# A change to a kernel

A Trainium2 kernel in Tile. Each change is traced through the code before it is run; then its result is given, and at the end why.

## The inputs

From the reference program:

~~~python
kernel_name = 'mk_prb_d2_jaxref_r4_862a79'
~~~

The reference program's inputs, by name, type and shape:

~~~text
L0_attn_x: float32 [2, 2048, 256]
L0_attn_Wqa: float32 [256, 64]
L0_attn_Wqb: float32 [64, 256]
L0_attn_Wkva: float32 [256, 32]
L0_attn_Wkvb: float32 [32, 128]
L0_attn_Wout: float32 [256, 256]
L0_attn_bout: float32 [256]
L0_ffn_Wg: float32 [256, 8]
L0_ffn_W_in: float32 [8, 256, 1024]
L0_ffn_W_out: float32 [8, 512, 256]
L1_attn_key_param: float32 [1, 32, 256]
L1_attn_Wq: float32 [256, 256]
L1_attn_bq: float32 [256]
L1_attn_Wk: float32 [256, 256]
L1_attn_bk: float32 [256]
L1_attn_Wv: float32 [256, 256]
L1_attn_bv: float32 [256]
L1_attn_Wo: float32 [256, 256]
L1_attn_bo: float32 [256]
L1_ffn_gate_w: float32 [8, 256]
L1_ffn_lb_bias: float32 [8]
L1_ffn_expert_gate_w: float32 [8, 128, 256]
L1_ffn_expert_up_w: float32 [8, 128, 256]
L1_ffn_expert_down_w: float32 [8, 256, 128]
L1_ffn_shared_gate_w: float32 [256, 256]
L1_ffn_shared_up_w: float32 [256, 256]
L1_ffn_shared_down_w: float32 [256, 256]
~~~

## The kernel

This version passes the check below. Parts that the changes do not touch are left out, as marked.

~~~python
from contextlib import ExitStack
from itertools import cycle
import numpy as np
import concourse.bass as bass
import concourse.bass_types as bass_types
import concourse.tile as tile
from concourse import mybir
from concourse.masks import make_identity
from concourse._compat import with_exitstack
F32 = mybir.dt.float32
I32 = mybir.dt.int32
F32R = mybir.dt.float32r
# ... lines 13 to 15 left out
AX = mybir.AxisListType
PSUM = bass.MemoryType.PSUM
DRAM = bass.MemoryType.DRAM
B, S, E = 2, 2048, 256
NT = B * S
P = 128
NTILE = NT // P
NE = 8
# ... lines 24 to 29 stand in the diff
C_TRI, C_UP, C_REV, C_BASE, C_INVK, C_BLK, C_BLK4, C_KB, C_END = 0, 128, 256, 264, 272, 304, 336, 340, 341
def merge(a, b):
# ... lines 32 to 34 left out
    keyed.sort(key=lambda z: z[:2])
    return [f for _, _, f in keyed]
class Plan:
# ... lines 38 to 43 left out
    def ring(self, n):
        self.rings.append([n, []])
        return self.rings[-1]
    def hold(self, ring):
        h = Plan.Hold()
        h.ring, h.users = ring, []
        return h
    def add(self, eng, ns, f, after=(), new=(), use=(), lag=0, rank=0):
        t = Plan.Task()
        t.eng, t.ns, t.f, t.after, t.new, t.lag, t.rank = eng, ns, f, list(after), list(new), lag, rank
        t.next, t.end, t.way = [], None, 0
        for h in list(new) + list(use):
# ... lines 56 to 62 stand in the diff
            for u in t.after:
                u.next.append(t)
        for t in reversed(self.tasks):
            t.way = t.ns + t.lag + max([u.way for u in t.next], default=0)
        free = {}
        ready = [t for t in self.tasks if t.left == 0]
        def start(t):
            s = max(free.get(t.eng, 0), t.ready)
            seen = {}
            for h in t.new:
                n, held = h.ring
                k = len(held) + seen.get(id(held), 0) - n
                seen[id(held)] = seen.get(id(held), 0) + 1
                if k >= 0:
                    for u in held[k].users:
                        if u.end is None:
                            return None
                        s = max(s, u.end)
            return s
        total = 0
# ... lines 83 to 93 stand in the diff
            for u in t.next:
                u.left -= 1
                u.ready = max(u.ready, t.end)
                if u.left == 0:
                    ready.append(u)
        assert all(t.end is not None for t in self.tasks)
class Pinned:
    def __init__(self, tc, eng):
        self.tc, self.eng = tc, eng
# ... lines 103 to 105 left out
def bc(ap, axis, shape):
    return ap.unsqueeze(axis).broadcast_to(shape)
# ... lines 108 to 115 left out
):
    nc = tc.nc
# ... lines 118 to 128 stand in the diff
    A.dma_start(wa_sb[:, :, 0:96], wa.rearrange("(c p) m -> p c m", p=P))
    A.dma_start(wa_sb[:, :, 96:96 + NE], wg.rearrange("(c p) m -> p c m", p=P))
# ... lines 131 to 139 left out
    G.memset(ones, 1.0)
    ident_bf = keep.tile([P, P], BF16, name="ident_bf")
    G.tensor_copy(ident_bf, ident)
    tri_bf = keep.tile([P, P], BF16, name="tri_bf")
    G.tensor_copy(tri_bf, tri)
# ... lines 145 to 151 stand in the diff
        def stats(i):
            if i == 0:
                st["st"] = pool.tile([P, 4, 6], F32, tag="st", name="st")
                st["mv"] = pool.tile([P, 4, 2], F32, tag="mv", name="mv")
            pin(V.bn_stats(st["st"][:, i], xs[:, i]))
# ... lines 157 to 172 left out
        def norm(i):
# ... lines 174 to 178 left out
        key = pool.tile([P, n, NE], F32, tag="key", name="key")
# ... lines 180 to 186 left out
    def top2_steps(p, p2, key, kmx, oh, val, n, pin=lambda ins: ins):
# ... lines 188 to 207 left out
    with ExitStack() as actx:
        attw = actx.enter_context(tc.tile_pool(name="attw", bufs=1))
        vap = actx.enter_context(tc.tile_pool(name="vap", bufs=2))
        atp = actx.enter_context(tc.tile_pool(name="atp", bufs=2))
        esp = actx.enter_context(tc.tile_pool(name="esp", bufs=4))
        xgp = actx.enter_context(tc.tile_pool(name="xgp", bufs=2))
        ps2 = actx.enter_context(tc.tile_pool(name="ps2", bufs=2, space=PSUM))
        pssc = actx.enter_context(tc.tile_pool(name="pssc", bufs=3, space=PSUM))
        psav = actx.enter_context(tc.tile_pool(name="psav", bufs=1, space=PSUM))
        low = attw.tile([96 + NE, NT], F32, name="low")
        wq16 = attw.tile([64, 2, 16, 16], F32, name="wq16")
# ... lines 219 to 225 stand in the diff
        NKS, NQS, NES, NXG = 5, 4, 4, 2
        ksl = [attw.tile([P, 4, 512], F32R, name=f"ks{i}") for i in range(NKS)]
        qsl = [attw.tile([P, 4, 512], F32R, name=f"q{i}") for i in range(NQS)]
        qd = [dram.tile([P, 4, 512], F32, name=f"qd{i}") for i in range(16)]
        kd = [dram.tile([64, 4, 512], F32, name=f"kd{i}") for i in range(8)]
        def pin(ins):
            return tc.keep_in_program_order(ins)
# ... lines 233 to 236 left out
        def sdma(*args):
            pin(SP.dma_start(*args))
# ... lines 239 to 244 stand in the diff
            V.tensor_tensor(onecol[:, g:g + 1], ident[:, r0:r0 + 1], ident[:, r0 + 1:r0 + 2], ALU.add)
        def clean_q(i):
            pin(G.memset(qsl[i].bitcast(F32), 0.0))
        def clean_k(i):
            for g in range(4):
                pin(A.activation(ksl[i][:, g].rearrange("p (a n) -> p a n", n=P), bc(ones, 1, [P, 4, P]), AF.Copy,
                                 scale=onecol[:, g:g + 1]))
        st = [{} for _ in range(8)]
        cs16 = {}
        def load_tables(blk):
            cs16[blk] = xgp.tile([P, 2, 512], F32, tag="xt", name="cs16")
# ... lines 256 to 258 left out
            ps = ps2.tile([P, 2, 512], F32, tag="ps2", name="cs128")
# ... lines 260 to 262 left out
        def fetch(grp):
            st[grp]["x"] = xgp.tile([P, 4, E], F32, tag="xg", name="xg")
            for i in range(0, 4, 2):
                eng = A if grp == 0 and i else SP
                pin(eng.dma_start(st[grp]["x"][:, i:i + 2], xv[:, 4 * grp + i:4 * grp + i + 2]))
        def normed(grp):
            tp = ps2.tile([P, 2, 512], F32, tag="ps2", name="tp")
# ... lines 270 to 275 left out
            ps = ps2.tile([P, 512], F32, tag="ps2", name="lw")
# ... lines 277 to 280 left out
            tp = ps2.tile([P, 4, NE], F32, tag="ps2", name="tpl")
# ... lines 282 to 286 left out
            ps = ps2.tile([P, 2, 512], F32, tag="ps2", name="pab")
# ... lines 288 to 311 left out
            pv = ps2.tile([P, 4, 4, 16], F32, tag="ps2", name="pv")
# ... lines 313 to 345 left out
                sc = ps2.tile([P, 2, 512], F32, tag="ps2", name="s1")
# ... lines 347 to 368 left out
            tp = ps2.tile([8, 512], F32, tag="ps2", name="mtT")
# ... lines 370 to 377 left out
        ess, avs, t3s, t3cs, rcs, atts, xos = {}, {}, {}, {}, {}, {}, {}
# ... lines 379 to 414 left out
                    atts[j // 4] = atp.tile([P, 2, 512], F32, tag="att", name="att")
# ... lines 416 to 422 left out
            po = ps2.tile([P, 2, E], F32, tag="ps2", name="po")
# ... lines 424 to 431 left out
        NK = 2 * NTILE
# ... lines 433 to 453 left out
            ps = ps2.tile([P, 2, NK * NE], F32, tag="ps2", name="before")
# ... lines 455 to 459 left out
        def route_place():
            ohf = rt["a"][:, 0].rearrange("p (k e) -> p k e", e=NE)
            tot, cum, before = rt["a"][:, 1], rt["b"][:, 0], rt["b"][:, 1]
            ke = lambda v: v.rearrange("p (k e) -> p k e", e=NE)
# ... lines 464 to 474 left out
            def slots():
# ... lines 476 to 482 left out
            def gates():
                pin(V.tensor_tensor(gate_sb, rt["val"], kp.rearrange("p (k t) -> p k t", k=2), ALU.mult))
                pin(V.tensor_tensor(mx, gate_sb[:, 0], gate_sb[:, 1], ALU.add))
                pin(V.tensor_scalar(mx, mx, 1e-9, None, ALU.max))
                pin(V.reciprocal(rs, mx))
# ... lines 488 to 507 stand in the diff
        order = ([0, 1, 4, 2, 5, 3, 6, 7] + blk(0, 2) + pairs(blk(0, 3), blk(1, 0))
                 + blk(1, 1) + blk(1, 2) + blk(1, 3))
        nch = lambda j: 4 * (j // 4 % 4) + 4
        INF = 10 ** 9
        HOP, SWITCH, ISSUE, LAND = 150, 190, 620, 2300
# ... lines 513 to 515 left out
        def on(eng, dur, ready=0):
            T[eng] = max(T[eng], ready) + dur
            return T[eng] + HOP
# ... lines 519 to 522 left out
        def later(eng, dur, ready, f, then=None, rank=1):
            jobs.append([rank, len(jobs) + model["n"], eng, dur, ready, f, then])
            model["n"] += 1
        def flush():
            now, done = T["PE"], False
            for job in sorted(jobs, key=lambda z: z[:2]):
                rank, _, eng, dur, ready, f, then = job
# ... lines 530 to 542 left out
        def ring(n):
            return [0] * n
        free2, free_sc, free_es = ring(2), ring(3), ring(NES)
        xg, xt = ring(NXG), ring(NXG)
        def take(r):
            r.append(None)
            return len(r) - 1
# ... lines 550 to 556 left out
        at = {}
# ... lines 558 to 580 left out
                def go(k, t):
                    if k == len(steps):
                        at["x", grp] = t
                    else:
                        later("G" if k == 5 else "V", costs[k], t, steps[k], lambda t: go(k + 1, t if 3 < k < 6 else t - HOP))
# ... lines 586 to 621 left out
            later("G", 1270, free2[-1], lambda: pin(G.tensor_tensor(box["tt"][:, 0], box["tt"][:, 0], box["tt"][:, 1], ALU.add)),
                  summed)
# ... lines 624 to 645 left out
        waiting = {}
# ... lines 647 to 655 left out
        def q_loads():
            while at["q_next"] < len(order):
                s = at["q_next"]
                j = order[s]
                if j not in waiting or (s >= NQS and when("done", order[s - NQS]) == INF):
                    return
                t = max(waiting[j], 0 if s < NQS else when("done", order[s - NQS]))
# ... lines 663 to 682 left out
            def go(k, t):
                if k == len(steps):
                    at["choose"] = t
                    count()
                else:
                    later("V", costs[k], t, steps[k], lambda t: go(k + 1, t - HOP + (600 if k == 0 else 0)))
# ... lines 689 to 739 left out
        def refetches():
            for bq in list(fetched_out):
                if can(xg, NXG) <= T["PE"] and "routed" in at:
                    i = take(xg)
                    fetched_out.pop(bq)
                    def landed(t, bq=bq, i=i):
                        later("G", 2500, t, lambda: add_bias(bq), lambda t: at.update({("xo", bq): t, ("xoi", bq): i}))
                    later("S", ISSUE, T["PE"], lambda bq=bq: refetch(bq), landed)
        projects = []
        def p_project(bq, i0):
# ... lines 750 to 755 stand in the diff
            if "routed" not in at or at["routed"] > T["PE"] or scat["ti"] == NTILE:
                return
            now = T["PE"]
            while scat["loaded"] < min(NTILE, scat["ti"] + 3):
# ... lines 760 to 765 left out
            else:
                j, c, _ = scs[i]
# ... lines 768 to 771 left out
            if scat["normed"] < ti:
                if when("row", ti) <= now:
                    scat["normed"] = ti
                    norm_row(ti)
# ... lines 776 to 782 stand in the diff
                    scat["k"], scat["ti"] = 0, ti + 1
        def scores_at(now):
# ... lines 785 to 819 left out
        def do_values():
# ... lines 821 to 823 left out
            ready = max(when("es", j, c, 0), when("es", j, c, 1), at.get("av", 0) if c == 0 else 0, when("v", j // 16, c // 4))
            t = pe("av", 40 + 790 * width(j, c) // 512, ready)
            for k in range(2):
# ... lines 827 to 832 stand in the diff
                def scaled(t):
                    if j % 2:
                        later("V", 710, t, lambda: normalize(j, 2), lambda t: j % 4 == 3 and projects.append(
# ... lines 836 to 862 left out
        def candidates():
# ... lines 864 to 867 left out
                yield t - now + sw("sc") - (150 if T["A"] < now + 300 else 0), t, do_scores
            if pos["av"] < len(avq):
# ... lines 870 to 875 stand in the diff
                yield t - now + sw("f") - 400, t, do_flip
            if pos["u"] < len(units):
# ... lines 878 to 887 left out
            if projects:
# ... lines 889 to 891 left out
                def go():
                    if i0:
                        projects.pop(0)
                    else:
                        projects[0][1] = 2
                    p_project(bq, i0)
                yield t - now + late, t, go
        for i in range(3):
            clean_q(i)
# ... lines 901 to 915 stand in the diff
            keys_back()
            scatter()
            flush()
            cand = [z for z in candidates() if z[1] < INF]
# ... lines 920 to 930 left out
    x_sb = ctx.enter_context(tc.tile_pool(name="xp", bufs=1)).tile([P, NTILE, E], F32, name="x_sb")
    l1w = ctx.enter_context(tc.tile_pool(name="l1w", bufs=1))
# ... lines 933 to 940 left out
    lb_sb = l1w.tile([P, NE], F32, name="lb_sb")
    mctx = ctx.enter_context(ExitStack())
    moew = mctx.enter_context(tc.tile_pool(name="moew", bufs=2, side="right"))
    def next_expert(e):
# ... lines 945 to 960 stand in the diff
            v = v.rearrange("p (a b c) -> p a b c", a=shape[1], b=shape[2])
        return v
# ... lines 963 to 975 left out
    A.dma_start(lb_sb, lb)
    with tc.tile_pool(name="moe", bufs=2) as mp, tc.tile_pool(name="moeh", bufs=3) as hp, \
# ... lines 978 to 989 stand in the diff
                for dc in range(2):
                    tp = mtp.tile([P, 512], F32, tag="tp", name="tp")
                    for i in range(m):
                        PE.transpose(tp[:, P * i:P * i + P], rows[:, c0 + i, P * dc:P * dc + P], ident)
# ... lines 994 to 997 left out
            if e + 1 < NE:
                rows = load_rows(e + 1)
# ... lines 1000 to 1004 left out
            for s0 in (0, 512, 1024):
                n = min(512, CAP - s0)
                hT = mp.tile([P, 4, 512], F32, tag="hT", name="hT")
                for f in range(4):
# ... lines 1009 to 1014 left out
                    ge = hp.tile([P, 512], F32, tag="ge", name="ge")
                    A.activation(ge[:, :n], pa[:, :n], AF.Gelu)
                    V.tensor_tensor(hT[:, f, :n], ge[:, :n], pg[:, :n], ALU.mult)
                for i in range(n // P):
# ... lines 1019 to 1028 stand in the diff
    cctx.close()
    l1x = ctx.enter_context(tc.tile_pool(name="l1x", bufs=1))
    fg_sb = l1x.tile([P, 2, 2, P], F32, name="fg_sb")
    fu_sb = l1x.tile([P, 2, 2, P], F32, name="fu_sb")
    fd_sb = l1x.tile([P, 2, E], F32, name="fd_sb")
    SP.dma_start(fg_sb, fg[:, :, NE:NE + 2])
    SP.dma_start(fu_sb, fu[:, :, NE:NE + 2])
# ... lines 1036 to 1042 stand in the diff
        NK = 2 * NTILE
        NG = NT // 512
        NZ = 3
        head = lc.tile([P, H1, NPAT], F32, name="head")
        G.memset(head, 1.0)
        G.memset(head[:, :, 0:1], 0.0)
        bias = fold_tile(P, 512)
# ... lines 1050 to 1070 left out
        for cc in range(2):
            shp = [P, H1, NPAT]
            blk = cst_sb[:, C_BLK + H1 * cc:C_BLK + H1 * cc + H1]
# ... lines 1074 to 1081 left out
        ps = lps.tile([P, H1, NPAT], F32, tag="tp", bufs=2, name="big")
# ... lines 1083 to 1088 left out
        ps = lps.tile([P, H1, 16], F32, tag="tp", bufs=2, name="big")
        for ic in range(2):
            PE.matmul(ps, lhsT=keysR[:, ic], rhs=sq["wv"][:, ic], start=ic == 0, stop=False)
        PE.matmul(ps, lhsT=ones[0:1], rhs=bv_sb, start=False, stop=True)
        blk4 = cst_sb[:, C_BLK4:C_BLK4 + 4]
        for i in range(4):
            V.tensor_scalar(vbd[:, :, i], ps, blk4[:, i:i + 1], None, ALU.mult)
        plan = Plan()
# ... lines 1097 to 1135 stand in the diff
                pV.tensor_scalar(rstd.bitcast(I32), t.bitcast(I32), -1, 0x5f3759df, ALU.mult, ALU.add)
                for _ in range(3):
                    pV.scalar_tensor_tensor(t, rstd, -0.5, rstd, ALU.mult, ALU.mult)
                    pV.tensor_tensor(t, t, v, ALU.mult)
                    pV.scalar_tensor_tensor(rstd, t, 1.5, rstd, ALU.add, ALU.mult)
                pV.scalar_tensor_tensor(nmr, mv[:, :, 0], -1.0, rstd, ALU.mult, ALU.mult)
            roots_ = add("V", 2200, roots, stats)
# ... lines 1143 to 1150 stand in the diff
                hold, st = plan.hold(r_tp), {}
                def flip(dc=dc, st=st):
                    st["tp"] = psum("tp")
# ... lines 1154 to 1171 left out
        summed = {ti: [] for ti in range(NTILE)}
        def activate(after, hold, st, first, ps="ps", tag="h", new=(), use=()):
            hs = plan.hold(r_si)
# ... lines 1175 to 1180 left out
            a = add("A", 610, silu, after, new=[hs], use=hold[:1])
            return add("V", 690, mult, [a], new=new, use=[hs] + hold[1:] + list(use))
        def shared(blk):
# ... lines 1184 to 1195 stand in the diff
                st["acc"] = psum("acc")
                for e in range(2):
                    for i in range(4):
                        pPE.matmul(st["acc"][:, i], lhsT=st["h", e][:, P * i:P * i + P], rhs=fd_sb[:, e],
                                   start=e == 0 and i % 2 == 0, stop=e == 1 and i % 2 == 1)
# ... lines 1201 to 1215 stand in the diff
            room = zbuf[NZ - 1].rearrange("p h i s -> p (h i s)")
            oh = room[:, 0:512].rearrange("p (k t e) -> p k t e", k=2, e=NE)
            tot, cum = (room[:, 512 * i:512 * i + 512].rearrange("p (e k) -> p e k", e=NE) for i in (1, 2))
            sg, key2 = (room[:, 1536 + 256 * i:1792 + 256 * i].rearrange("p (t e) -> p t e", e=NE) for i in range(2))
            cmp = lc.tile([P, NW, NE], F32, name="cmp")
            key = cmp[:, 0:NTILE]
# ... lines 1222 to 1226 left out
            mean = lc.tile([P, NE], F32, name="mean1")
            pcol = lc.tile([P, 1], F32, name="pcol")
            iota = lc.tile([P, NW], F32, name="iota")
            slotf = lc.tile([P, NK], F32, name="slotf")
            ke = lambda v: v.rearrange("p e k -> p (e k)").rearrange("p (k e) -> p k e", e=NE)
            ohk = oh.rearrange("p k t e -> p (k t) e")
# ... lines 1233 to 1246 left out
                pV.tensor_copy(tot, st["ps"][:, 1].rearrange("p (k e) -> p e k", e=NE))
# ... lines 1248 to 1258 left out
            def slots():
                pV.tensor_tensor(ke(tot), st["ps"][:, 0].rearrange("p (k e) -> p k e", e=NE),
                                 cum.rearrange("p e k -> p k e"), ALU.add)
# ... lines 1262 to 1264 left out
            def stretches():
                end = small[:, 1]
# ... lines 1267 to 1279 left out
            def totals():
                st["tt"] = psum("po")
                pPE.matmul(st["tt"][:, 0:2 * NE], lhsT=ones, rhs=sums.rearrange("p v e -> p (v e)"), start=True, stop=True)
            def means():
                tt = st["tt"][:, 0:2 * NE].rearrange("p (v e) -> p v e", v=2)
# ... lines 1285 to 1292 stand in the diff
            nn = add("V", 400, numbers_, [p], use=[hold])
            t = add("A", 1900, scores, list(logged))
# ... lines 1295 to 1297 left out
            p = add("PE", 1800, counts, [t], new=[hold])
            t = add("V", 6000, running, [p], use=[hold])
            t = placed["slots"] = add("V", 2700, slots, [t], use=[hold])
            placed["which"] = add("V", 1700, stretches, [t, nn])
# ... lines 1302 to 1317 stand in the diff
            hw, hr, hx, st = plan.hold(r_w), plan.hold(r_rows), plan.hold(r_xg), {}
            loads = []
            for v in range(2):
                def fetch(v=v):
                    if v == 0:
# ... lines 1323 to 1334 stand in the diff
                def flip(dc=dc, s2=s2):
                    s2["tp"] = psum("tp")
                    for i in range(4):
                        pPE.transpose(s2["tp"][:, P * i:P * i + P], st["rows"][:, i, P * dc:P * dc + P], ident)
# ... lines 1339 to 1345 left out
            def hidden():
                st["ps"] = [psum("gu") for _ in range(2)]
                for z, p_ in enumerate(st["ps"]):
                    for v in range(2):
                        for dc in range(2):
                            pPE.matmul(p_[:, 256 * v:256 * v + 256], lhsT=st["w"][:, v, E * z + P * dc:E * z + P * dc + P],
                                       rhs=st["xg"][:, dc, 256 * v:256 * v + 256], start=dc == 0, stop=dc == 1)
# ... lines 1353 to 1355 left out
            hold, hy = plan.hold(r_acc), plan.hold(r_ys)
            def down():
                st["acc"] = psum("acc")
                for i in range(4):
# ... lines 1360 to 1380 stand in the diff
            for i in range(4):
                hold, st = plan.hold(r_pz), {}
                def go(i=i, st=st):
                    pz = st["pz"] = psum("pz")
                    for dc in range(2):
                        xi = xT[:, dc, b * S:b * S + S].rearrange("p (m i) -> p i m", i=16)[:, 4 * c + i]
                        pPE.matmul(pz, lhsT=xi, rhs=WK[:, dc], start=dc == 0, stop=False)
                    pPE.matmul(pz, lhsT=row3, rhs=bqK, start=False, stop=True)
# ... lines 1389 to 1393 left out
        def sparsemax(b, c, after):
# ... lines 1395 to 1412 left out
                    def copy(k=k, w=w, views=views):
                        cv, nv = views()
                        ce, ne = (v.rearrange("p n (x k) -> p n x k", k=k)[:, :, 0::2 * w // k - 1] for v in (cv, nv))
                        pA.copy(ne, ce)
# ... lines 1417 to 1453 left out
        flipped, weighed, projected = {}, {}, {0: [], 1: []}
# ... lines 1455 to 1479 left out
        def project(b, h):
            st, hold = {}, plan.hold(r_po)
            def go():
                po = st["po"] = psum("po")[:, 0:E]
                for cc in range(2):
                    pPE.matmul(po, lhsT=oT[:, cc, h], rhs=wo_sb[:, cc], start=cc == 0, stop=False)
                pPE.matmul(po, lhsT=row3, rhs=bo3, start=False, stop=True)
# ... lines 1487 to 1491 left out
        def store(blk):
            def go():
                pS.dma_start(out.rearrange("(t p) d -> p t d", p=P)[:, 4 * blk:4 * blk + 4], x_sb[:, 4 * blk:4 * blk + 4])
            add("S", 700, go, sum((summed[4 * blk + i] for i in range(4)), []), lag=2500)
        for grp in range(NG):
            prepare(grp)
        for blk in range(NG):
# ... lines 1499 to 1520 stand in the diff
    ang = np.outer(np.arange(S, dtype=f), inv).astype(f)
    cos, sin = np.zeros((4, 32, S), f), np.zeros((4, 32, S), f)
# ... lines 1523 to 1555 left out
    rows = lambda w: w.transpose(2, 0, 1).reshape(2, P, -1, P).transpose(1, 0, 2, 3)
# ... lines 1557 to 1571 left out
def kernel(**inputs):
# ... lines 1573 to 1577 left out
    for name, a in _layout(_np, {k: _np.asarray(v) for k, v in inputs.items()}).items():
        a = _np.ascontiguousarray(a)
        arrays[f"in_{name}_dram"] = a
        args[name] = nc.dram_tensor(f"in_{name}_dram", a.shape, mybir.dt.from_np(a.dtype), kind="ExternalInput").ap()
    args["out"] = nc.dram_tensor("out_0_dram", (NT, E), F32, kind="ExternalOutput").ap()
# ... lines 1583 to 1586 left out
~~~

## The check

Each version is built for the chip and then run in the instruction-level simulator with its race detector on. The run must end, and the outputs must be finite and agree with the reference within bounds. A version can fail by a data race, a semaphore race, a deadlock, NaN or inf, wrong values, a read of memory that it has not written, or a refusal by the build. The simulator fills memory that was never written with NaN and refuses most reads of bytes that still belong to an earlier tile. Tile gives a tile its slot at its first write; tiles of one tag take their slots in the order in which the code first writes them, while other ready work may be reordered; a deadlock over slots is found when the kernel is built. The race detector takes semaphore waits and drains, with what follows from them, as order. Queue order serves between TensorE's matmuls and transposes, except in the row-tile case below; on another engine it does not order a compute instruction's write after an earlier compute instruction's read, whatever the distance. It also counts as data races, when nothing orders them, two engines on one PSUM bank and 32-partition quadrant, reads included; two matmuls from different row tiles of one tiling mode into one bank and quadrant; and two Pool instructions in which different Q7 cores both read or both write the same 16 partitions, the cores being counted from each operand's start partition. A wait on an engine's compute instruction covers its earlier compute instructions. Most reads of SBUF or PSUM bytes last written under another tensor's name are refused, padding included.

## Change 1, to the kernel above

~~~diff
--- before.py
+++ after.py
@@ -24,6 +24,7 @@
 CAP = 1280
 NSLOT = NE * CAP
 FF = 512
+ROW = E + 2
 NW = NSLOT // 256
 H1, NPAT = 16, 32
 EPS = 1e-5
@@ -56,7 +57,7 @@
             h.users.append(t)
         self.tasks.append(t)
         return t
-    def write(self):
+    def write(self, until=0, slow=1):
         near = 60
         for t in self.tasks:
             t.left, t.ready = len(t.after), 0
@@ -83,11 +84,13 @@
         while ready:
             cand = [(s, t) for t in ready for s in [start(t)] if s is not None]
             s0, t0 = min(cand, key=lambda z: z[0])
-            s, t = max((z for z in cand if z[1].eng == t0.eng and z[0] <= s0 + near), key=lambda z: (-z[1].rank, z[1].way))
+            soon = s0 + 0.4 * t0.ns
+            s, t = max((z for z in cand if z[1].eng == t0.eng and z[0] <= (soon if z[1].rank < t0.rank else s0 + near)), key=lambda z: (-z[1].rank, z[1].way))
             for h in t.new:
                 h.ring[1].append(h)
-            t.at, t.end = s, s + t.ns + t.lag
-            free[t.eng] = s + t.ns
+            ns = t.ns * (slow if t.eng == "PE" and s < until else 1)
+            t.at, t.end = s, s + ns + t.lag
+            free[t.eng] = s + ns
             total = max(total, t.end)
             t.f()
             ready.remove(t)
@@ -118,11 +121,11 @@
     V, A, G, PE, SP = nc.vector, nc.scalar, nc.gpsimd, nc.tensor, nc.sync
     keep = ctx.enter_context(tc.tile_pool(name="keep", bufs=1))
     dram = ctx.enter_context(tc.tile_pool(name="dram", bufs=1, space=DRAM))
-    buf = dram.tile([NSLOT, E], F32, name="buf")
-    oe = dram.tile([NSLOT + P, E], F32, name="oe")
+    buf = dram.tile([NSLOT, ROW], F32, name="buf")
+    oe = dram.tile([2 * NT, E], F32, name="oe")
     x1 = dram.tile([NT, E], F32, name="x1")
     wall = dram.tile([NE * P, 3 * E], F32, name="wall")
-    y1 = dram.tile([NSLOT, E], F32, name="y1")
+    buf1 = dram.tile([NSLOT, E + 1], F32, name="buf1")
     xv = x.rearrange("(t p) d -> p t d", p=P)
     wa_sb = keep.tile([P, 2, 96 + NE], F32, name="wa_sb")
     cst_sb = keep.tile([P, C_END], F32, name="cst_sb")
@@ -145,7 +148,8 @@
     mean_sb = keep.tile([P, NTILE], F32, name="mean_sb")
     rstd_sb = keep.tile([P, NTILE], F32, name="rstd_sb")
     idx_sb = keep.tile([P, 2, NTILE], I32, name="idx_sb")
-    gate_sb = keep.tile([P, 2, NTILE], F32, name="gate_sb")
+    meta = keep.tile([P, 2, NTILE, 2], F32, name="meta")
+    gate_sb = meta[:, :, :, 1]
     def layernorm_steps(pool, xs, mean, rstd, tiles, pin=lambda ins: ins, newton=None):
         N = newton or V
         st = {}
@@ -219,7 +223,7 @@
         wkv16 = attw.tile([96, 12, 16], F32, name="wkv16")
         wout_sb = attw.tile([P, 2, E], F32, name="wout_sb")
         bout_sb = attw.tile([P, E], F32, name="bout_sb")
-        zero = attw.tile([P, E], F32, name="zero")
+        zero = attw.tile([P, ROW], F32, name="zero")
         lgs = attw.tile([P, NTILE, NE], F32, name="lgs")
         sel16 = attw.tile([16, 8, 16], F32, name="sel16")
         onecol = attw.tile([P, 4], F32, name="onecol")
@@ -239,6 +243,9 @@
         SP.dma_start(wkv16[64:96, 0:8], wkvb[:, 0:256].rearrange("k (v c) -> k v c", c=32)[..., 0:16])
         SP.dma_start(wkv16[64:96, 8:12], wkvb[:, 256:320].rearrange("k (g c) -> k g c", c=16))
         SP.dma_start(wq16, wqb.rearrange("k v t (g c) -> k v (t g) c", g=4)[..., 0:16])
+        number = attw.tile([P, 2, NTILE], I32, name="number")
+        G.iota(number, pattern=[[NT, 2], [P, NTILE]], base=0, channel_multiplier=1)
+        G.tensor_copy(meta[:, :, :, 0], number)
         V.tensor_copy(sel16, bc(ident[0:16, 0:16], 1, [16, 8, 16]))
         for g in range(4):
             r0 = 64 - 64 * (g % 2) + 2 * (g // 2)
@@ -488,20 +495,25 @@
                 pin(V.tensor_tensor(gate_sb, gate_sb, bc(rs, 1, [P, 2, NTILE]), ALU.mult))
             return [running, place, slots, gates]
         def clear(i):
-            sdma(buf[1024 * i:1024 * i + 1024].rearrange("(p a) d -> p a d", a=8), bc(zero, 1, [P, 8, E]))
+            for b, n in ((buf, ROW), (buf1, E + 1)):
+                sdma(b[1024 * i:1024 * i + 1024].rearrange("(p a) d -> p a d", a=8), bc(zero[:, 0:n], 1, [P, 8, n]))
+            if i < NT // 512:
+                sdma(oe[1024 * i:1024 * i + 1024].rearrange("(p a) d -> p a d", a=8), bc(zero[:, 0:E], 1, [P, 8, E]))
         def load_out_weights():
             for g in range(4):
                 for i in range(2):
                     sdma(wout_sb[32 * g + 16 * i:32 * g + 16 * i + 16], wout[32 * g:32 * g + 16, i:4:2])
             sdma(bout_sb, bout.broadcast_to([P, E]))
         xss = {}
+        ways = bass_types.dram_disjoint_views(buf[:], 4)
         def load_row(ti):
-            xss[ti] = atp.tile([P, E], F32, tag="xs", bufs=3, name="xs")
-            sdma(xss[ti], xv[:, ti])
+            xss[ti] = atp.tile([P, ROW], F32, tag="xs", bufs=3, name="xs")
+            sdma(xss[ti][:, 0:E], xv[:, ti])
         def norm_row(ti):
-            pin(G.tensor_scalar(xss[ti], xss[ti], mean_sb[:, ti:ti + 1], rstd_sb[:, ti:ti + 1], ALU.subtract, ALU.mult))
+            pin(G.tensor_scalar(xss[ti][:, 0:E], xss[ti][:, 0:E], mean_sb[:, ti:ti + 1], rstd_sb[:, ti:ti + 1], ALU.subtract, ALU.mult))
         def dispatch(ti, k):
-            pin(G.indirect_dma_start(buf[:], bass.IndirectOffsetOnAxis(ap=idx_sb[:, k, ti:ti + 1], axis=0),
+            pin(G.tensor_copy(xss[ti][:, E:ROW], meta[:, k, ti]))
+            pin(G.indirect_dma_start(ways[(2 * ti + k) % 4], bass.IndirectOffsetOnAxis(ap=idx_sb[:, k, ti:ti + 1], axis=0),
                                      xss[ti], None, bounds_check=NSLOT - 1, oob_is_err=False))
         blk = lambda b, qb: [16 * b + 4 * qb + t for t in range(4)]
         pairs = lambda u, v: [j for uv in zip(u, v) for j in uv]
@@ -750,6 +762,7 @@
             t = use2(1720, "p", 0, lambda: project(bq, i0))
             free2.append(on("V", 700, t))
             if i0 == 2:
+                at["atts"] -= 1
                 later("S", ISSUE, free2[-1], lambda: store_sum(bq), lambda t: give(xg, at["xoi", bq], t - LAND))
         scat = {"ti": 0, "loaded": 0, "next": 0, "normed": -1, "k": 0}
         def scatter():
@@ -776,7 +789,7 @@
                     scat["ok"] = on("G", 1230)
             elif now >= max(scat["next"], scat["ok"]):
                 dispatch(ti, scat["k"])
-                on("G", 1050)
+                on("G", 1250)
                 scat["next"] = now + 5200
                 scat["k"] += 1
                 if scat["k"] == 2:
@@ -827,6 +840,7 @@
                 give(free_es, NES + 2 * n + k, t)
             pos["av"] += 1
             if c == nch(j) - 1:
+                at["atts"] = at.get("atts", 0) + (j % 4 == 1)
                 normalize(j, 0)
                 at["av"] = on("V", 710, t)
                 e = on("V", 250)
@@ -870,6 +884,8 @@
                 j, c = avq[pos["av"]]
                 t = max(now, when("es", j, c, 0), when("es", j, c, 1), at.get("av", 0) if c == 0 else 0,
                         when("v", j // 16, c // 4))
+                if c == nch(j) - 1 and j % 4 == 1 and at.get("atts", 0) == 2:
+                    t = INF
                 yield t - now + sw("av"), t, do_values
             if flips:
                 t = max(now, when("neg", flips[0]), free2[-2])
@@ -901,15 +917,15 @@
         clean_k(0)
         prefetch()
         prefetch()
-        pin(G.memset(zero, 0.0))
+        pin(G.memset(zero[:, 0:E], 0.0))
+        pin(G.memset(zero[:, E:ROW], 1e6))
         for i in range(1, NKS):
             later("A", 2560, 6000 + 4000 * i, lambda i=i: clean_k(i), None, 2)
         for i in range(3, NQS):
             later("G", 2000, 3000 * i, lambda i=i: clean_q(i), None, 2)
         later("S", 9 * ISSUE, 40000, load_out_weights, None, 2)
-        later("S", ISSUE, 45000, lambda: sdma(oe[NSLOT:NSLOT + P], zero), None, 2)
         for i in range(NSLOT // 1024):
-            later("S", ISSUE, 50000 + 5000 * i, lambda i=i: clear(i), None, 2)
+            later("S", 3 * ISSUE, 50000 + 5000 * i, lambda i=i: clear(i), None, 2)
         while pos["av"] < len(avq) or jobs or projects or scat["ti"] < NTILE:
             prefetch()
             refetches()
@@ -945,16 +961,17 @@
         return load_expert(e, moew.tile([P, 2, 2 * FF], F32, tag="wi", name=f"wi{e}"),
                            moew.tile([P, 4, E], F32, tag="wt", name=f"wt{e}"))
     experts = [(wi0, wt0), next_expert(1)]
-    xn = l1w.tile([P, NTILE, E], F32, name="xn")
-    rows1 = [xn[:, 4 * i:4 * i + 4] for i in range(2)]
-    w1 = [xn[:, 8 + 6 * i:14 + 6 * i].rearrange("p t e -> p (t e)").rearrange("p (v c) -> p v c", v=2) for i in range(3)]
-    ys1 = xn[:, 26:30]
+    xn = l1w.tile([P, NTILE, E + 1], F32, name="xn")
+    xn_flat = xn.rearrange("p t e -> p (t e)")
+    rows1 = [xn_flat[:, 4 * (E + 1) * i:4 * (E + 1) * (i + 1)].rearrange("p (c e) -> p c e", c=4) for i in range(2)]
+    w1 = [xn_flat[:, 2080 + 1536 * i:3616 + 1536 * i].rearrange("p (v c) -> p v c", v=2) for i in range(3)]
+    ys1 = xn_flat[:, 6688:6688 + 4 * E].rearrange("p (c e) -> p c e", c=4)
     spare = {"at": 12 * E}
     def fold_tile(*shape):
         n = int(np.prod(shape[1:]))
         at = spare["at"]
         spare["at"] += n
-        v = xn.rearrange("p t e -> p (t e)")[0:shape[0], at:at + n]
+        v = xn_flat[0:shape[0], at:at + n]
         if len(shape) == 3:
             v = v.rearrange("p (a b) -> p a b", a=shape[1])
         if len(shape) == 4:
@@ -978,12 +995,17 @@
             tc.tile_pool(name="moetp", bufs=2, space=PSUM) as mtp, \
             tc.tile_pool(name="moeps", bufs=2, space=PSUM) as mps:
         def load_rows(e):
-            rows = mp.tile([P, 10, E], F32, tag="rows", name="rows")
+            rows = mp.tile([P, 10, ROW], F32, tag="rows", name="rows")
             SP.dma_start(rows, buf[CAP * e:CAP * e + CAP].rearrange("(c p) d -> p c d", p=P))
             return rows
         rows = load_rows(0)
+        out_ways = bass_types.dram_disjoint_views(oe[:], 4)
         for e in range(NE):
             wi, wt = experts[e]
+            to = mp.tile([P, 10], I32, tag="to", name="to")
+            V.tensor_copy(to, rows[:, :, E])
+            gates_e = mp.tile([P, 10], F32, tag="gates", name="gates")
+            V.tensor_copy(gates_e, rows[:, :, E + 1])
             inT = mp.tile([P, 2, CAP], F32, tag="inT", name="inT")
             for c0 in (0, 4, 8):
                 m = min(4, 10 - c0)
@@ -1019,10 +1041,11 @@
                     py = mps.tile([P, E], F32, tag="py", name="py")
                     for f in range(4):
                         PE.matmul(py, lhsT=hT[:, f, P * i:P * i + P], rhs=wt[:, f], start=f == 0, stop=f == 3)
-                    ys = hp.tile([P, E], F32, tag="ys", name="ys")
-                    V.tensor_copy(ys, py)
-                    r0 = CAP * e + s0 + P * i
-                    SP.dma_start(oe[r0:r0 + P], ys)
+                    c = s0 // P + i
+                    ys = hp.tile([P, E], F32, tag="ys", bufs=6, name="ys")
+                    V.tensor_scalar(ys, py, gates_e[:, c:c + 1], None, ALU.mult)
+                    G.indirect_dma_start(out_ways[c % 4], bass.IndirectOffsetOnAxis(ap=to[:, c:c + 1], axis=0), ys, None,
+                                         bounds_check=2 * NT - 1, oob_is_err=False)
             if e + 2 < NE:
                 experts.append(next_expert(e + 2))
     mctx.close()
@@ -1036,7 +1059,7 @@
     SP.dma_start(fd_sb, fd[:, NE:NE + 2])
     xT = l1x.tile([P, 2, NT], F32, name="xT")
     scale = l1x.tile([P, NTILE, NE], F32, name="scale")
-    with tc.tile_pool(name="l1a", bufs=2) as lp, tc.tile_pool(name="l1g", bufs=4) as gp, \
+    with tc.tile_pool(name="l1a", bufs=2) as lp, \
             tc.tile_pool(name="l1c", bufs=1) as lc, \
             tc.tile_pool(name="l1ps", bufs=1, space=PSUM) as lps:
         R = 4 * H1
@@ -1097,39 +1120,50 @@
         add = plan.add
         pV, pA, pG, pPE, pS = (Pinned(tc, e) for e in (V, A, G, PE, SP))
         r_tp, r_po, r_pz, r_gu, r_acc = plan.ring(2), plan.ring(1), plan.ring(1), plan.ring(2), plan.ring(1)
-        r_row, r_xg, r_si, r_h, r_hs, r_aT = plan.ring(4), plan.ring(1), plan.ring(2), plan.ring(2), plan.ring(2), plan.ring(2)
+        r_to, r_xg, r_si, r_h, r_hs, r_aT = plan.ring(4), plan.ring(1), plan.ring(2), plan.ring(2), plan.ring(2), plan.ring(2)
         r_w, r_rows, r_ys = plan.ring(3), plan.ring(2), plan.ring(1)
         r_lane = plan.ring(1)
         def psum(tag):
             shape, bufs = {"tp": ([P, 512], 2), "gu": ([P, 512], 2), "po": ([P, 512], 1), "pz": ([P, 512], 1),
                            "acc": ([P, 4, E], 1)}[tag]
             return lps.tile(shape, F32, tag=tag, bufs=bufs, name=tag)
-        def gather_row(src, idx):
-            row = gp.tile([P, E], F32, tag="row", name="row")
-            pG.indirect_dma_start(row, None, src[:], bass.IndirectOffsetOnAxis(ap=idx, axis=0))
-            return row
-        normed, turned, logged = {}, {}, []
+        def results(src, k, grp, dst):
+            pS.dma_start(dst, src[NT * k + 512 * grp:NT * k + 512 * grp + 512].rearrange("(c p) d -> p c d", p=P))
+        zbuf = [lc.tile([P, H1, 4, NPAT], F32, name=f"z{i}") for i in range(NZ)]
+        zs = {(b, c): zbuf[(4 * b + c) % NZ] for b in range(2) for c in range(4)}
+        land0 = [zbuf[1 + i // 2].rearrange("p h i s -> p (h i s)")[:, 1024 * (i % 2):1024 * (i % 2) + 1024].rearrange(
+            "p (c e) -> p c e", c=4) for i in range(4)]
+        land1 = [xn_flat[:, 1024 * i:1024 * i + 1024].rearrange("p (c e) -> p c e", c=4) for i in range(8)]
+        r_land = plan.ring(4), plan.ring(8)
+        turn_land = cycle(land0), cycle(land1)
+        def add_results(src, which_, grp, after, xn4=None):
+            xs = x_sb[:, 4 * grp:4 * grp + 4]
+            last = []
+            for k in range(2):
+                hold, st = plan.hold(r_land[which_]), {}
+                direct = k == 0 and xn4 is not None
+                def load(k=k, st=st, direct=direct):
+                    st["at"] = xn4 if direct else next(turn_land[which_])
+                    results(src, k, grp, st["at"])
+                def take(st=st):
+                    pV.tensor_tensor(xs, xs, st["at"], ALU.add)
+                d = add("S", 1700, load, after, new=[] if direct else [hold], lag=3500)
+                last = [add("V", 1220, take, [d] + last, use=[] if direct else [hold])]
+            return last
+        normed, turned, logged, added = {}, {}, [], []
         def prepare(grp):
             mv = lc.tile([P, 4, 2], F32, name=f"mv{grp}")
             sm = lc.tile([P, 4, 4], F32, name=f"sm{grp}")
             rstd, v, t, nmr = (sm[:, i] for i in range(4))
+            xn4 = xn[:, 4 * grp:4 * grp + 4, 0:E]
             stats = []
+            added.extend(add_results(oe, 0, grp, [], xn4))
             for i in range(4):
-                ti = 4 * grp + i
-                last = []
-                for k in range(2):
-                    hold, st = plan.hold(r_row), {}
-                    def go(k=k, ti=ti, st=st):
-                        st["row"] = gather_row(oe, idx_sb[:, k, ti:ti + 1])
-                    def take(k=k, ti=ti, st=st):
-                        pV.scalar_tensor_tensor(x_sb[:, ti], st["row"], gate_sb[:, k, ti:ti + 1], x_sb[:, ti], ALU.mult, ALU.add)
-                    g = add("G", 1000, go, new=[hold], lag=2300)
-                    last = [add("V", 480, take, [g] + last, use=[hold])]
-                def stat(ti=ti, i=i):
+                def stat(ti=4 * grp + i, i=i):
                     st6 = lp.tile([P, 6], F32, tag="st", name="st")
                     pV.bn_stats(st6, x_sb[:, ti])
                     pV.bn_aggr(mv[:, i], st6)
-                stats.append(add("V", 590, stat, last))
+                stats.append(add("V", 610, stat, added[-1:]))
             def roots():
                 pV.tensor_scalar(v, mv[:, :, 1], EPS, None, ALU.add)
                 pV.tensor_scalar(t.bitcast(I32), v.bitcast(I32), 1, None, ALU.logical_shift_right)
@@ -1143,8 +1177,8 @@
             n4 = normed[grp] = []
             for i in range(4):
                 def norm(ti=4 * grp + i, i=i):
-                    pA.activation(xn[:, ti], x_sb[:, ti], AF.Identity, bias=nmr[:, i:i + 1], scale=rstd[:, i:i + 1])
-                n4.append(add("A", 420, norm, [roots_]))
+                    pA.activation(xn[:, ti, 0:E], x_sb[:, ti], AF.Identity, bias=nmr[:, i:i + 1], scale=rstd[:, i:i + 1])
+                n4.append(add("A", 600, norm, [roots_]))
             g0 = 512 * grp
             t2 = turned[grp] = []
             for dc in range(2):
@@ -1184,12 +1218,15 @@
             st, hs, held = {}, [], [plan.hold(r_hs) for _ in range(2)]
             for e in range(2):
                 hold = [plan.hold(r_gu) for _ in range(2)]
-                def hidden(e=e):
-                    st["ps", e] = [psum("gu") for _ in range(2)]
-                    for p_, w in zip(st["ps", e], (fg_sb, fu_sb)):
-                        for dc in range(2):
-                            pPE.matmul(p_, lhsT=w[:, dc, e], rhs=xT[:, dc, 512 * blk:512 * blk + 512], start=dc == 0, stop=dc == 1)
-                p = add("PE", 3500, hidden, turned[blk] + ([] if e == 0 else [p]), new=hold + (held if e == 0 else []), rank=4)
+                def hidden(z, e=e):
+                    if z == 0:
+                        st["ps", e] = [psum("gu") for _ in range(2)]
+                    for dc in range(2):
+                        pPE.matmul(st["ps", e][z], lhsT=(fg_sb, fu_sb)[z][:, dc, e], rhs=xT[:, dc, 512 * blk:512 * blk + 512],
+                                   start=dc == 0, stop=dc == 1)
+                p = add("PE", 1750, lambda f=hidden: f(0), turned[blk] + ([] if e == 0 else [p]),
+                        new=hold + (held if e == 0 else []), rank=4)
+                p = add("PE", 1750, lambda f=hidden: f(1), [p], use=hold, rank=3)
                 hs.append(activate([p], hold, st, ("h", e), ("ps", e), "hs", use=held))
             hold = plan.hold(r_acc)
             def down():
@@ -1201,15 +1238,13 @@
             def add_():
                 xs = x_sb[:, 4 * blk:4 * blk + 4]
                 pV.tensor_tensor(xs, xs, st["acc"], ALU.add)
-            p = add("PE", 3600, down, hs, new=[hold], use=held, rank=4)
+            p = add("PE", 3600, down, hs, new=[hold], use=held, rank=3)
             v = add("V", 1220, add_, [p] + normed[blk], use=[hold])
             for i in range(4):
                 summed[4 * blk + i].append(v)
         slot1 = lc.tile([P, NK], I32, name="slot1")
-        gate1 = lc.tile([P, NK], F32, name="gate1")
+        mean_of = lc.tile([P, NW], F32, name="mean_of")
         which = lc.tile([P, NW], I32, name="which")
-        zbuf = [lc.tile([P, H1, 4, NPAT], F32, name=f"z{i}") for i in range(NZ)]
-        zs = {(b, c): zbuf[(4 * b + c) % NZ] for b in range(2) for c in range(4)}
         placed = {}
         def router():
             shp = [P, NTILE, NE]
@@ -1285,8 +1320,12 @@
                 pV.tensor_scalar(mean, tt[:, 1], 1.0, None, ALU.max)
                 pV.reciprocal(mean, mean)
                 pV.tensor_tensor(mean, mean, tt[:, 0], ALU.mult)
-                pV.tensor_tensor(ke(tot), ohk, bc(mean, 1, [P, NK, NE]), ALU.mult)
-                pV.tensor_reduce(gate1, ke(tot), AX.X, ALU.add)
+                one = room[:, 1536:1536 + NW * NE].rearrange("p (i e) -> p i e", e=NE)
+                pV.tensor_copy(one[:, :, 1:NE], cmp[:, :, 0:NE - 1])
+                pV.memset(one[:, :, 0], 1.0)
+                pV.tensor_tensor(one[:, :, 0:NE - 1], one[:, :, 0:NE - 1], cmp[:, :, 0:NE - 1], ALU.subtract)
+                pV.tensor_tensor(one, one, bc(mean, 1, [P, NW, NE]), ALU.mult)
+                pV.tensor_reduce(mean_of, one, AX.X, ALU.add)
             two = top2_steps(sg, key, key2, kmx, oh, val, NTILE, lambda i: tc.keep_in_program_order(i))
             hold = plan.hold(r_po)
             p = add("PE", 300, numbers, [], new=[hold])
@@ -1302,16 +1341,21 @@
             t = add("V", 4200, weights, [t])
             hold = plan.hold(r_po)
             p = add("PE", 300, totals, [t], new=[hold])
-            placed["gates"] = add("V", 2000, means, [p], use=[hold])
-        ways = bass_types.dram_disjoint_views(buf[:], 4)
-        sent = []
-        def dispatch(ti):
-            for k in range(2):
-                def go(k=k):
-                    pG.indirect_dma_start(ways[2 * (ti % 2) + k], bass.IndirectOffsetOnAxis(
-                        ap=slot1[:, NTILE * k + ti:NTILE * k + ti + 1], axis=0), xn[:, ti], None,
-                        bounds_check=NSLOT - 1, oob_is_err=False)
-                sent.append(add("G", 1200, go, [placed["slots"]] + turned[ti // 4], lag=2300))
+            placed["gates"] = add("V", 2800, means, [p, placed["which"]], use=[hold])
+        ways1 = bass_types.dram_disjoint_views(buf1[:], 4)
+        sent, sent_of = [], {}
+        def dispatch(k, q):
+            def mark():
+                pV.tensor_copy(xn[:, 8 * q:8 * q + 8, E], meta[:, k, 8 * q:8 * q + 8, 0])
+            m = add("V", 160, mark, sent_of[k - 1, q] if k else normed[2 * q] + normed[2 * q + 1])
+            out_ = sent_of[k, q] = []
+            for ti in range(8 * q, 8 * q + 8):
+                def go(ti=ti):
+                    i = NTILE * k + ti
+                    pG.indirect_dma_start(ways1[ti % 4], bass.IndirectOffsetOnAxis(ap=slot1[:, i:i + 1], axis=0), xn[:, ti], None,
+                                          bounds_check=NSLOT - 1, oob_is_err=False)
+                out_.append(add("G", 1200, go, [placed["slots"], m] + turned[ti // 4], lag=2300))
+            sent.extend(out_)
         stored = []
         turn_w, turn_rows = cycle(w1), cycle(rows1)
         def routed(j):
@@ -1323,12 +1367,17 @@
                         st["w"] = next(turn_w)
                     pG.indirect_dma_start(st["w"][:, v], None, wall[:], bass.IndirectOffsetOnAxis(
                         ap=which[:, 2 * j + v:2 * j + v + 1], axis=0))
-                loads.append(add("G", 1300, fetch, [placed["which"]] + sent[0:36] + loads, new=[hw] if v == 0 else [],
+                loads.append(add("G", 1300, fetch, [placed["which"]] + sent[32:56] + loads, new=[hw] if v == 0 else [],
                                  use=[hw] if v else [], lag=3500))
             def rows_():
                 st["rows"] = next(turn_rows)
-                pS.dma_start(st["rows"], buf[512 * j:512 * j + 512].rearrange("(c p) d -> p c d", p=P))
+                pS.dma_start(st["rows"], buf1[512 * j:512 * j + 512].rearrange("(c p) d -> p c d", p=P))
+            def places():
+                st["to"] = lp.tile([P, 4], I32, tag="to", bufs=4, name="to")
+                pV.tensor_copy(st["to"], st["rows"][:, :, E])
             r = add("S", 700, rows_, sent, new=[hr], lag=3000)
+            hto = plan.hold(r_to)
+            i4 = add("V", 160, places, [r], new=[hto], use=[hr])
             copies = []
             for dc in range(2):
                 hold, s2 = plan.hold(r_tp), {}
@@ -1360,21 +1409,20 @@
                     pPE.matmul(st["acc"][:, i], lhsT=st["h"][:, P * i:P * i + P], rhs=st["w"][:, i // 2, 2 * E:3 * E],
                                start=True, stop=True)
             def out_():
-                pA.copy(ys1, st["acc"])
-            def store_():
-                pS.dma_start(y1[512 * j:512 * j + 512].rearrange("(c p) d -> p c d", p=P), ys1)
+                for v in range(2):
+                    i = 2 * j + v
+                    pA.activation(ys1[:, 2 * v:2 * v + 2], st["acc"][:, 2 * v:2 * v + 2], AF.Copy, scale=mean_of[:, i:i + 1])
             p = add("PE", 1900, down, [h], new=[hold], use=[hh, hw], rank=2)
-            a = add("A", 1020, out_, [p], new=[hy], use=[hold])
-            stored.append(add("S", 700, store_, [a], use=[hy], lag=3000))
-        def combine(ti):
-            for k in range(2):
-                hold, st, i = plan.hold(r_row), {}, NTILE * k + ti
-                def go(i=i, st=st):
-                    st["row"] = gather_row(y1, slot1[:, i:i + 1])
-                def take(i=i, st=st):
-                    pV.scalar_tensor_tensor(x_sb[:, ti], st["row"], gate1[:, i:i + 1], x_sb[:, ti], ALU.mult, ALU.add)
-                g = add("G", 1250, go, stored, new=[hold], lag=2500)
-                summed[ti].append(add("V", 560, take, [g, placed["gates"]], use=[hold]))
+            a = add("A", 1220, out_, [p, placed["gates"]], new=[hy], use=[hold])
+            for i in range(4):
+                def send(i=i):
+                    pG.indirect_dma_start(out_ways[i], bass.IndirectOffsetOnAxis(ap=st["to"][:, i:i + 1], axis=0), ys1[:, i], None,
+                                          bounds_check=2 * NT - 1, oob_is_err=False)
+                stored.append(add("G", 1200, send, [a, i4], use=[hy, hto], lag=2300))
+        def combine(grp):
+            last = add_results(oe, 1, grp, stored)
+            for i in range(4):
+                summed[4 * grp + i] += last
         sorted_, scanned = {}, []
         def scores(b, c, after):
             made = []
@@ -1499,22 +1547,23 @@
             shared(blk)
         router()
         placed["all"] = [placed["gates"], placed["which"]]
-        for ti in list(range(8, NTILE)) + list(range(8)):
-            dispatch(ti)
+        for k in range(2):
+            for q in (1, 2, 3, 0):
+                dispatch(k, q)
         for j in range(NW // 2):
             routed(j)
         order = [(b, c) for b in range(2) for c in range(4)]
         for n, (b, c) in enumerate(order):
-            sparsemax(b, c, flipped[order[n - NZ]] if n >= NZ else [placed["gates"]] if n == NZ - 1 else [])
+            sparsemax(b, c, flipped[order[n - NZ]] if n >= NZ else [placed["gates"]] if n == NZ - 1 else added if n else [])
             attend(b, c)
             if c == 3:
                 for h in range(H1):
                     project(b, h)
-        for ti in range(NTILE):
-            combine(ti)
+        for grp in range(NG):
+            combine(grp)
         for blk in range(NG):
             store(blk)
-        plan.write()
+        plan.write(60000, 1.8)
 def _constants(np):
     f = np.float32
     inv = (f(1.0) / f(10000.0) ** (np.arange(0, 16, 2, dtype=f) / f(16))).astype(f)
~~~

### Trace

1. Hunks in order.
- `ROW = E + 2` = 258.
- `Plan.write` gains `until`, `slow` and a wider window for lower ranks; emission order only.
- DRAM: `buf` [10240, 258], `oe` [8192, 256], new `buf1` [10240, 257], `y1` removed.
- `gate_sb` becomes `meta[:, :, :, 1]`; `zero` [P, 258]; `number` iota fills `meta[..., 0]`.
- `clear` fills `buf`, `buf1`, `oe`.
- `xs` tiles widen to 258; `dispatch` copies meta into columns 256:258 and scatters through `ways`.
- `at["atts"]` counter limits live `att` tiles.
- `zero` memsets 0 and 1e6; three DMAs per `clear`.
- `xn` [P, 32, 257]; `rows1`, `w1`, `ys1`, `fold_tile` become flat views.
- Layer-0 experts: `to`, `gates_e`, gated `ys` scattered into `oe` by `out_ways`.
- Pool `l1g` removed; `results`, `land0` in `zbuf[1:3]`, `land1` in `xn_flat`.
- `norm` writes `xn[:, ti, 0:E]`; shared `hidden` split; `mean_of` replaces `gate1`.
- Layer-1 `dispatch(k, q)` with `mark`; `routed` scatters `ys1` into `oe`; `combine` by group.

2. Indices. `pattern=[[NT, 2], [P, NTILE]]`, multiplier 1, gives k·4096 + 128·ti + p; the last is 4096 + 3968 + 127 = 8191, equal to `bounds_check=2 * NT - 1` and exact in fp32. `results` reads row NT·k + 512·grp + 128·c + p, token (4·grp + c)·128 + p. The two numberings agree.

3. Clears. i = 0..9 cover 10240 rows of `buf` and `buf1`; `i < NT // 512` gives i = 0..7, rows 0..8191 of `oe`. `zero[:, 0:257]` puts 1e6 in column 256 of `buf1`; `buf` gets 1e6 in 256 and 257. An empty slot has x = 0, destination 1000000 > 8191, and `oob_is_err=False` drops it; 1e6 times a finite row stays finite. A dropped layer-0 choice leaves a zero row in `oe`.

4. Layer-0 `dispatch`, ti = 0. k = 0: Pool copy into `xss[0][:, 256:258]`, scatter via `ways[0]`. k = 1: the copy overwrites columns the first DMA reads. Is that write ordered? Both accesses name the tile `xss[ti]`, so Tile tracks the write after read and waits on the DMA's completion. `meta[:, k, ti]` is [P, 2], column 0 written by the iota copy, column 1 by `gates()`; `scatter` returns until `"routed" in at`. All 258 columns are written before the first scatter. Source and destination of the Pool copy both start at partition 0, so the Q7 cores match.

5. Do the `ways` views lose order? Slots are unique per choice, so the four ways write different rows. How the views relate to `buf` for the clears and `load_rows` lies in `dram_disjoint_views`, whose body is not printed. Overflowing choices formerly had the zero rows `oe[NSLOT:NSLOT + P]`; an index of 10240 or more fails `bounds_check=NSLOT - 1` and is skipped. The lines computing `idx_sb` are left out.

6. Experts. `to` and `gates_e` are read from `rows` at the top of trip e, before `rows = load_rows(e + 1)` rebinds the name. c = s0/128 + i runs 0..3, 4..7, and 8..9 for n = 256, inside [P, 10]. `ys` is PSUM `py` times an SBUF pointer scalar on VectorE, one PSUM input. Each (k, token) number sits in one slot, so no `oe` row is hit twice in the layer.

7. `xn_flat` has 32·257 = 8224 elements. `rows1`: 0..1028, 1028..2056. `w1`: 2080..3616, 3616..5152, 5152..6688. `ys1`: 6688..7712. `land1`: 0..8192. The first three are disjoint. `rows_` waits on all `sent`, so tiles 0..7 are already scattered. `ys1` (tiles 26..30) is written after the `rows_` chain.

8. `fetch` overwrites tiles 8 (2056..2313) to 26 (6682..6939). `sent[0:32]` is k = 0; `sent[32:56]` is k = 1, q = 1, 2, 3, tiles 8..31. Each k = 1 `mark` has `after=sent_of[0, q]`, so both reads of those tiles are emitted first; `turned` precedes every send. The overwrite is covered.

9. `fold_tile` views start at 3072; if its call is the first, `bias` takes 3072..3584, as before in flat terms, now tiles 11..13. They are written and read in straight-line code before `plan.write` emits any load into `xn4`, so Tile orders the overwrite. Any later read of a fold view from a plan task is in lines left out.

10. `mark` writes `xn[:, 8q:8q+8, 256]`; `norm` writes columns 0:256; `xn[:, ti]` is thus fully written before its scatter. The k = 1 mark overwrites after the k = 0 sends, on the tracked tile.

11. `prepare`. k = 0 loads straight into `xn4` [P, 4, 256]; `take` adds it; `stat` follows `added[-1:]`, a slice taken at that moment, and `norm` overwrites `xn4` after `roots_`. k = 1 uses `land0`: halves of `zbuf[1]` and `zbuf[2]`, each 16·4·32 = 2048 long; ring 4 matches the cycle of 4, hold and view taken in the same task. Is `room` (`zbuf[2]`) overwritten early? `scores` follows `logged`, which depends on each group's norm, hence on every `take`; the line filling `logged` is left out. `zbuf[1]` is first used at n = 1, which waits on `added`; n = 0 uses `zbuf[0]`.

12. Second use of `oe`. The scatters follow all `prepare` loads by the chain through `sent`. Is any row stale? `NW` = 40 blocks of 256; 8192 choices padded per expert need at most 8192 + 8·255 = 10232 ≤ 10240 slots, so every row is rewritten if padding works as `which` implies. `combine` loads wait on `stored`, which also frees `land1`; ring 8 serves 16 loads.

13. `mean_of`. With `cmp[i, e]` = 1 once block i lies past the end of expert e, `one[e] = cmp[e-1] - cmp[e]`, `one[0] = 1 - cmp[0]`, `one[7] = cmp[6]` is a one-hot. The lines writing `cmp` in `stretches` are left out, and `key` aliases `cmp[:, 0:32]`; `means` now waits on `placed["which"]`. `one` spans 1536..1856 of `room`, over `sg` and part of `key2`, after `weights` and `totals`. `out_` scales rows 2v..2v+1 with block 2j + v, the same pairing as `rhs=st["w"][:, i // 2]`. `AF.Copy` with a pointer scale into a flat view is one [P, 1] operand on ScalarE, dtype fp32.

14. Slots. `att` has 2 buffers: the counter rises at j % 4 == 1, falls at `i0 == 2`, and blocks a third; `projects` stays a candidate, so the loop advances. Tag `to` has bufs 4 against ring 4. Split `hidden`: `activate` follows the second half, and both holds list it as a user. In `write`, t0 still satisfies `z[0] <= s0 + near`, so `max` is never empty.

15. Space. Growth is small: `ys` 3 KiB more, `meta`, `number`, 128 B in `xn`; `l1g` frees 4 KiB. The totals cannot be formed.

16. Weighing. No printed line leads to a certain fault. The riskiest new accesses are the `w1` overwrite of `xn`, closed by `sent[32:56]`, and the reuse of `oe` through `out_ways`, closed by `add_results(oe, 1, grp, stored)`. Open points are the view tracking and the contents of `cmp`. The forecast is a pass.

Verdict before the run: it passes the check (chance of passing: 62 in 100).

### Result

The version passed the check. It also gave the right result on a Trainium2 chip.

## Why change 1 passed

A near version deadlocked:

~~~text
DeadlockException: Deadlock detected!
Tile att_3509 (needed by I-3510, InstStreamTranspose from kernel.py::424) is waiting for a slot of tag 'att' (without tag= or offset=, a tile's tag is its name) of pool 'atp' (bufs=2); all of that tag's slots are held by att_1173, att_2066.
Tile po_3533 (needed by I-3534, InstMatmult from kernel.py::239) is waiting for a slot of tag 'ps2' of pool 'ps2' (bufs=2); all of that tag's slots are held by s1_3520, s1_3523.
If the tiles on a line above must be live at the same time, raise bufs= for their tag or give some of them another tag.
  line 1630, in kernel: with tile.TileContext(nc) as tc:
~~~

From that version to this one:

~~~diff
--- before.py
+++ after.py
@@ -126,5 +126,4 @@
     x1 = dram.tile([NT, E], F32, name="x1")
     wall = dram.tile([NE * P, 3 * E], F32, name="wall")
-    y1 = dram.tile([2 * NT, E], F32, name="y1")
     buf1 = dram.tile([NSLOT, E + 1], F32, name="buf1")
     xv = x.rearrange("(t p) d -> p t d", p=P)
@@ -764,4 +763,5 @@
             free2.append(on("V", 700, t))
             if i0 == 2:
+                at["atts"] -= 1
                 later("S", ISSUE, free2[-1], lambda: store_sum(bq), lambda t: give(xg, at["xoi", bq], t - LAND))
         scat = {"ti": 0, "loaded": 0, "next": 0, "normed": -1, "k": 0}
@@ -841,4 +841,5 @@
             pos["av"] += 1
             if c == nch(j) - 1:
+                at["atts"] = at.get("atts", 0) + (j % 4 == 1)
                 normalize(j, 0)
                 at["av"] = on("V", 710, t)
@@ -884,4 +885,6 @@
                 t = max(now, when("es", j, c, 0), when("es", j, c, 1), at.get("av", 0) if c == 0 else 0,
                         when("v", j // 16, c // 4))
+                if c == nch(j) - 1 and j % 4 == 1 and at.get("atts", 0) == 2:
+                    t = INF
                 yield t - now + sw("av"), t, do_values
             if flips:
@@ -1356,5 +1359,4 @@
         stored = []
         turn_w, turn_rows = cycle(w1), cycle(rows1)
-        out_ways = bass_types.dram_disjoint_views(y1[:], 4)
         def routed(j):
             hw, hr, hx, st = plan.hold(r_w), plan.hold(r_rows), plan.hold(r_xg), {}
@@ -1419,5 +1421,5 @@
                 stored.append(add("G", 1200, send, [a, i4], use=[hy, hto], lag=2300))
         def combine(grp):
-            last = add_results(y1, 1, grp, stored)
+            last = add_results(oe, 1, grp, stored)
             for i in range(4):
                 summed[4 * grp + i] += last
~~~

Tag `att` has two slots (`atp`, `bufs=2`), and, as the decrement in `p_project` implies (most of `project` is left out), a slot comes free only after `project` has read its tile. The message gives the rule: tiles of one tag that are live together need that many slots.

In the near version, I-3510, the first write of `att_3509`, waited while `att_1173` and `att_2066` held both slots. Meanwhile `po_3533`, the output tile of `project`, waited for `ps2`, held by `s1_3520` and `s1_3523`. The readers of those `s1` tiles were likely pinned behind I-3510; the message does not name them.

This version counts live tiles. `at["atts"]` rises at the last chunk of a `j` with `j % 4 == 1` and falls once `project(bq, 2)` is written. At a count of 2, when the next value chunk is the last of another such `j`, `t = INF` removes `do_values` from the candidates, so the freeing projection is written before a third tile. The other lines that differ move layer 1's results from `y1` to `oe` and use neither `atp` nor `ps2`.

If `avq`, which is not printed, follows `order`, counts rise at j = 1, 5, 9, 13, 17, 21, 25, 29. At each stop at least one held block is complete: at 9 blocks 0 and 1, at 17 the block of j = 8..11.

The earlier kernel passed without a counter, likely because its modelled costs placed projections early enough; `on("G", 1250)` and `3 * ISSUE` can shift that order (not run separately). The chip run also gave right values.

The trace in hindsight. Step 14 decided it: the counter "blocks a third" `att` tile. It did not trace the cycle through `ps2`, and step 16 ranked `w1` and `oe` above this place.

Step 1 is false in "three DMAs per `clear`": i = 0..7 issue three, i = 8 and 9 issue two.

Step 9's "3072..3584" for `bias` assumes no earlier `fold_tile` call in left-out lines. Steps 5, 11, 12 and 13 rested on unprinted code (`dram_disjoint_views`, `idx_sb`, `logged`, padding, `cmp`), and step 14 on the unprinted conditions for creating `att` and offering a projection.

The pass settles view ordering under the race detector. The right values on the chip settle `cmp` and the padding for these inputs.

To carry over. When a change alters the costs in a hand-modelled emission order with pinned instructions, count for each pool tag how many tiles can be first written before the instruction that frees the oldest one, and compare that with `bufs`. Check also that the freeing instruction can get its own slot, as `po` needs one of `ps2`.
